# A change to a kernel

A Trainium2 kernel in raw Bass. Each change is traced through the code before it is run; then its result is given, and at the end why.

## The inputs

From the reference program:

~~~python
kernel_name = 'mk_prb_d1_jaxref_r8_f050e0'
~~~

The reference program's inputs, by name, type and shape:

~~~text
L0_attn_x: float32 [2, 1024, 128]
L0_attn_Wq: float32 [128, 128]
L0_attn_Wk: float32 [128, 128]
L0_attn_Wv: float32 [128, 128]
L0_attn_g_scale: float32 []
L0_ffn_g1: float32 [128]
L0_ffn_g2: float32 [128]
L0_ffn_wq: float32 [128, 128]
L0_ffn_wk: float32 [128, 32]
L0_ffn_wv: float32 [128, 32]
L0_ffn_wo: float32 [128, 128]
L0_ffn_gate: float32 [128, 4]
L0_ffn_w1: float32 [4, 128, 384]
L0_ffn_w2: float32 [4, 384, 128]
L0_ffn_w3: float32 [4, 128, 384]
~~~

## The kernel

This version passes the check below. Parts that the changes do not touch are left out, as marked.

~~~python
from contextlib import ExitStack
import concourse.bass as bass
from concourse import mybir
F32 = mybir.dt.float32
BF16 = mybir.dt.bfloat16
ALU = mybir.AluOpType
ACT = mybir.ActivationFunctionType
AX = mybir.AxisListType
ds = bass.ds
P = 128
BATCH, SEQ, DIM = 2, 1024, 128
TILES = BATCH * SEQ // P
SEQ_TILES = SEQ // P
CT = 4
CHUNKS = TILES // CT
CHUNK = CT * P
HEADS, KV_HEADS, HD = 16, 4, 8
GROUP = 4
GROUPS = HEADS // GROUP
ITERS = BATCH * GROUPS
PARTS = 4
HEAD_COLS = PARTS * HD
WINDOW = 3 * HD
TERMS = 3 * WINDOW
BIAS_ROW = 96
Q_WINDOWS, K_WINDOWS = (0, 0, HD), (0, HD, 0)
QK_HEADS = 2 * HEADS
ROPE_HEADS = HEADS + KV_HEADS
QK_COLS, ROPE_COLS, V_COLS = 2 * DIM, ROPE_HEADS * HD, DIM + KV_HEADS * HD
EXPERTS, HIDDEN = 4, 384
HT = HIDDEN // P
LN_EPS, RMS_EPS, NORM_EPS = 1e-5, 1.1920928955078125e-07, 1e-12
MASKED = -1e30
BIG = 3e38
BANK = 512
SLOT = 2 * BANK
COS_STEPS = [(j, h, 1) for j in range(SEQ_TILES) for h in range(GROUP)]
CAUSAL_STEPS = ([(j, h, 1) for j in range(4) for h in range(GROUP)]
                + [(j, h, 2) for j in (4, 5) for h in (0, 2)] + [(6, 0, 4), (7, 0, 4)])
STEPS = len(COS_STEPS) + len(CAUSAL_STEPS)
MAX_PIECES = [(t, p) for t in range(SEQ_TILES) for p in range(1 + t // 4)]
COS_JOBS = ([("out_causal", 0, 0), ("out_causal", 1, 0)]
            + [("max", h, n) for h in (0, 1) for n in range(len(MAX_PIECES))] + [("neg_max", 0, 0)]
            + [("max", h, n) for h in (2, 3) for n in range(len(MAX_PIECES))] + [("neg_max", 1, 0)])
CAUSAL_JOBS = [("cos", 0, 0), ("cos", 1, 0), ("out_cos", 0, 0), ("out_cos", 1, 0), ("key", 0, 0), ("query", 0, 0)]
MAX_STEPS = 26
COS_ISSUED = ([0, 0, 0, 1, 2] + [2 + -(-(len(COS_JOBS) - 3) * (i + 1) // MAX_STEPS) for i in range(MAX_STEPS)]
              + [len(COS_JOBS)])
CAUSAL_ISSUED = [1, 2, 2, 2, 2, 2, 3, 4, 5] + [6] * (len(CAUSAL_STEPS) - 9)
JOBS = len(COS_JOBS) + len(CAUSAL_JOBS)
FIRST_JOBS = 4
assert STEPS % 2 == 0 and JOBS % 2 == 0 and FIRST_JOBS % 2 == 0
TILE_CREDIT = 2 * SEQ_TILES
RES_CREDIT = 3
LAID = {"q_cos": 48 * GROUP, "k_cos": 48 * GROUP, "query0": 96, "query1": 96, "key": 48, "neg_max0": 16, "neg_max1": 16}
def build(nc, x, wq_cos, wk_cos, wv_cos, g_scale, g1, g2, wq, wk, wv, wo, gate, w1, w2, w3,
          cos_table, sin_table, out):
    ctx = ExitStack()
    with ctx:
        def sb(name, shape, dt=F32):
            return ctx.enter_context(nc.sbuf_tensor(name, shape, dt))
        def sem(name):
            return ctx.enter_context(nc.semaphore(name))
# ... lines 64 to 87 left out
        q_cos_t = sb("q_cos_t", [P, GROUP, SEQ], BF16)
        k_cos_t = sb("k_cos_t", [P, GROUP, SEQ], BF16)
        q_causal_t = sb("q_causal_t", [P, GROUP, SEQ], BF16)
        k_causal_t = sb("k_causal_t", [P, SEQ], BF16)
# ... lines 92 to 102 left out
        room = probs[:, :, :, :].rearrange("p a h s -> p (a h s)")
        def part(start, size):
            return room[:, start:start + size]
        xn_stage = part(0, CHUNK)
# ... lines 107 to 126 left out
        ps = ctx.enter_context(nc.psum_tensor("ps", [P, 8, BANK], F32))
        acc = ps[:, 4:6, :]
        aux = [ps[:, 6 + i, :] for i in range(2)]
        aux_b = [a.bitcast(BF16) for a in aux]
        def slot(n):
            return ps[:, 2 * (n % 2):2 * (n % 2) + 2, :].rearrange("p b n -> p (b n)")
        s_x = [sem(f"x_landed{i}") for i in range(CHUNKS)]
        s_wqkv, s_small, s_w_rest, s_rope_t = sem("wqkv_landed"), sem("small_landed"), sem("rest_landed"), sem("tables_landed")
        s_const, s_clear, s_rows = sem("constants_made"), sem("buffers_cleared"), sem("rows_cleared")
        s_wscaled = sem("weights_scaled")
        s_dve0, s_stats, s_root0 = sem("dve_steps_stats"), sem("stats_made"), sem("roots_made")
        s_xn, s_xn_saved = sem("xn_staged"), sem("xn_saved")
        s_xt_ps, s_xt, s_proj = sem("xt_in_psum"), sem("xt_ready"), sem("projected")
        s_sq, s_vc, s_nsq, s_nroot = sem("squares_ready"), sem("v_copied"), sem("norm_squares_ready"), sem("norms_ready")
        s_dve1, s_rin, s_rope = sem("dve_steps_proj"), sem("rope_input_ready"), sem("rope_steps")
        s_again = sem("high_parts_again")
        s_hi, s_mid, s_res, s_lo = sem("high_parts"), sem("middle_parts"), sem("residues"), sem("low_parts")
        s_sc, s_pr = sem("scores_ready"), sem("probs_ready")
        s_pv, s_accfree = sem("key_tiles_used"), sem("acc_copied")
# ... lines 146 to 152 left out
        block = ctx.enter_context(nc.Block())
        def step_view(n, j, heads, causal):
            s = slot(n)
            if not causal or j < 4:
                return s[:, (j * P if causal else 0):SEQ].unsqueeze(1)
            width = SEQ - j * P
            if heads == 2:
                return s.rearrange("p (h n) -> p h n", h=2)[:, :, 0:width]
            return s[:, 0:heads * width].rearrange("p (h n) -> p h n", h=heads)
        @block.sync
        def _(sp):
            for c in range(CHUNKS):
                b, t0 = divmod(c * CT, SEQ_TILES)
                src = x[b, t0 * P:(t0 + CT) * P, :].rearrange("(t p) d -> p t d", p=P)
                dst = x_tok[:, c * CHUNK:(c + 1) * CHUNK].rearrange("p (t d) -> p t d", t=CT)
                sp.dma_start(dst, src).then_inc(s_x[c], 16)
            sp.dma_start(w_1[:, :, :], w1.rearrange("e i h -> i e h")).then_inc(s_w_rest, 16)
            sp.dma_start(w_3[:, :, :], w3.rearrange("e i h -> i e h")).then_inc(s_w_rest, 16)
            sp.dma_start(w_2[:, :, :], w2.rearrange("e (h i) d -> i (e h) d", i=P)).then_inc(s_w_rest, 16)
            sp.dma_start(w_o[:, :], wo).then_inc(s_w_rest, 16)
            sp.dma_start(w_gate[:, :], gate).then_inc(s_w_rest, 16)
            def lay_out(signal, src, dst, windows, heads):
                for h in heads:
                    for w, row in enumerate(windows):
                        sp.dma_start(dst[w * WINDOW:(w + 1) * WINDOW, h, :],
                                     parts_t[src][h * HEAD_COLS + row:h * HEAD_COLS + row + WINDOW, :])\
                          .then_inc(s_laid[signal], 16)
            def lay_out_cos(base):
                sp.wait_ge(s_free, base + 3)
                lay_out("q_cos", "q_cos", q_cos_t, Q_WINDOWS, range(GROUP))
                sp.wait_ge(s_free, base + 4)
                lay_out("k_cos", "k_cos", k_cos_t, K_WINDOWS, range(GROUP))
            sp.wait_ge(s_rows, 4)
            lay_out_cos(0)
            with sp.Fori(0, ITERS) as it:
                base = it * JOBS + FIRST_JOBS
                sp.wait_ge(s_free, base + 2)
                sp.wait_ge(s_sc, it * STEPS + 1)
                lay_out("key", "key", k_causal_t[:, :].unsqueeze(1), K_WINDOWS, range(1))
                lay_out("query0", "query", q_causal_t, Q_WINDOWS, (0, 1))
                lay_out("query1", "query", q_causal_t, Q_WINDOWS, (2, 3))
                for a in range(2):
                    sp.wait_ge(s_free, base + (COS_JOBS.index(("neg_max", a, 0)) + 3))
                    sp.dma_start(q_causal_t[BIAS_ROW:BIAS_ROW + 1, 2 * a:2 * a + 2, :], neg_max_t[:, a, :])\
                      .then_inc(s_laid[f"neg_max{a}"], 16)
                lay_out_cos(base + len(COS_JOBS))
            for name in ("q_cos", "k_cos"):
                sp.wait_ge(s_laid[name], (ITERS + 2) * LAID[name])
            for c in range(CHUNKS):
                b, t0 = divmod(c * CT, SEQ_TILES)
                dst = out[b, t0 * P:(t0 + CT) * P, :].rearrange("(t p) d -> p t d", p=P)
                sp.wait_ge(s_f3["y_used"], (c + 1) * EXPERTS + 2)
                sp.dma_start(dst, x_tok[:, c * CHUNK:(c + 1) * CHUNK].rearrange("p (t d) -> p t d", t=CT))\
                  .then_inc(s_f3["stored"], 16)
            sp.wait_ge(s_f3["stored"], 16 * CHUNKS)
        @block.gpsimd
        def _(pool):
# ... lines 210 to 216 left out
                                   base=0, pattern=[[-1, P]], channel_multiplier=1).then_inc(s_const, 1)
            pool.affine_select(out=mask_q[:, :], in_=mask_q[:, :], compare_op=ALU.is_ge, fill=MASKED,
                               base=0, pattern=[[-1, P]], channel_multiplier=1).then_inc(s_const, 1)
            pool.affine_select(out=mask_k[:, :], in_=mask_k[:, :], compare_op=ALU.is_ge, fill=MASKED,
                               base=0, pattern=[[1, P]], channel_multiplier=-1).then_inc(s_const, 1)
            pool.memset(v_cos_pad[:, :, :, HD:], 0.0).then_inc(s_clear, 1)
            pool.memset(v_causal_pad[:, :, HD:], 0.0).then_inc(s_clear, 1)
            pool.memset(neg_piece[:, :, :, :], BIG).then_inc(s_clear, 1)
            pool.memset(out_t[:, 1, :], 1.0).then_inc(s_clear, 1)
            pool.wait_ge(s_clear, 6)
            pool.memset(v_cos_pad[:, :, :, HD:HD + 1], 1.0).then_inc(s_clear, 1)
            pool.memset(v_causal_pad[:, :, HD:HD + 1], 1.0).then_inc(s_clear, 1)
            pool.wait_ge(s_rope_t, 32)
            with pool.Fori(0, CHUNKS) as c:
                pool.wait_ge(s_xn, CT * c + CT)
                pool.tensor_copy(xn[:, ds(c * CHUNK, CHUNK)], xn_stage).then_inc(s_xn_saved, 1)
                pool.wait_ge(s_rin, c + 1)
                pool.wait_ge(s_lo, 2 * c + 1)
                heads = CT * ROPE_HEADS
                table = ds((c % 2) * CT * HD, CT * HD)
                cos_c = cos_t[:, table].rearrange("p (t d) -> p t d", t=CT)
                sin_c = sin_t[:, table].rearrange("p (t d) -> p t d", t=CT)
# ... lines 239 to 249 left out
                pool.tensor_tensor(rope_a, rope_a, rope_b, ALU.add).then_inc(s_rope, 1)
                for n, (flat, count) in enumerate(((parts_cos, CT * QK_HEADS), (parts_rope, CT * ROPE_HEADS))):
                    pool.wait_ge(s_hi, 2 * c + (n + 1))
                    words = flat[:, ds(c * (count * HEAD_COLS), count * HEAD_COLS)].bitcast(F32)\
                        .rearrange("p (h w) -> p h w", w=HEAD_COLS // 2)
                    pool.tensor_copy(words[:, :, 3 * HD // 2:], words[:, :, 0:HD // 2]).then_inc(s_again, 1)
            with pool.Fori(0, ITERS) as it:
                b, g = it // GROUPS, it % GROUPS
                pool.wait_ge(s_pv, it * (2 * SEQ_TILES) + (TILE_CREDIT - SEQ_TILES))
# ... lines 259 to 269 left out
            pool.wait_ge(s_free, 2 + FIRST_JOBS + ITERS * JOBS + 2)
            with pool.Fori(0, CHUNKS) as c:
                b, t0 = c // 2, (c % 2) * CT
                pool.wait_ge(s_f1["t_ps"], c + 1)
# ... lines 274 to 286 left out
        def _(act):
            for n, (dst, src) in enumerate((
                    (w_qk[:, 0:128], wq_cos), (w_qk[:, 128:256], wk_cos), (w_qk[:, 256:384], wq),
                    (w_qk[:, 384:416], wk), (w_v[:, 0:128], wv_cos), (w_v[:, 128:160], wv))):
                act.dma_start(dst, src).then_inc(s_wqkv, 16)
            act.dma_start(g1_col[:, :], g1).then_inc(s_small, 16)
            act.dma_start(g2_col[:, :], g2).then_inc(s_small, 16)
            act.dma_start(g_col[:, :], g_scale).then_inc(s_small, 16)
            act.dma_start(cos_t[:, :], cos_table).then_inc(s_rope_t, 16)
            act.dma_start(sin_t[:, :], sin_table).then_inc(s_rope_t, 16)
            act.wait_ge(s_stats, 1)
            act.activation(roots[:, :, :], roots[:, :, :], ACT.Sqrt).then_inc(s_root0, 1)
            with act.Fori(0, CHUNKS) as c:
                act.wait_ge(s_xt_ps, c + 1)
                act.wait_ge(s_proj, c + 1)
                act.activation(xn_t, ps[:, 6, :], ACT.Copy).then_inc(s_xt, 1)
                act.wait_ge(s_proj, c + 2)
                act.wait_ge(s_nsq, c + 1)
                act.activation(squares.rearrange("p (t n) -> p t n", t=CT), ps[:, 0:CT, 0:QK_COLS],
                               ACT.Square).then_inc(s_sq, 1)
                v_ps = ps[:, 4:6, 0:2 * V_COLS].rearrange("p b (t n) -> p b t n", t=2)
                act.activation(v_cos[:, ds(c * CHUNK, CHUNK)].rearrange("p (b t n) -> p b t n", b=2, t=2),
                               v_ps[:, :, :, 0:DIM], ACT.Copy).then_inc(s_vc, 1)
                act.wait_ge(s_nsq, c + 2)
                act.activation(norms, norms, ACT.Sqrt).then_inc(s_nroot, 1)
                a_parts = parts_cos[:, ds(c * (CT * QK_HEADS * HEAD_COLS), CT * QK_HEADS * HEAD_COLS)]\
                    .rearrange("p (h s d) -> p h s d", s=PARTS, d=HD)
                r_parts = parts_rope[:, ds(c * (CT * ROPE_HEADS * HEAD_COLS), CT * ROPE_HEADS * HEAD_COLS)]\
                    .rearrange("p (h s d) -> p h s d", s=PARTS, d=HD)
                unit_h = unit.rearrange("p (h d) -> p h d", d=HD)
                rope_h = rope_a.rearrange("p (h d) -> p h d", d=HD)
                act.wait_ge(s_res, 3 * c + (RES_CREDIT + 1))
                act.activation(a_parts[:, :, 0, :], unit_h, ACT.Copy).then_inc(s_hi, 1)
                act.wait_ge(s_rope, 4 * c + 4)
                act.activation(r_parts[:, :, 0, :], rope_h, ACT.Copy).then_inc(s_hi, 1)
                act.wait_ge(s_res, 3 * c + (RES_CREDIT + 2))
                act.activation(a_parts[:, :, 1, :], unit_h, ACT.Copy).then_inc(s_mid, 1)
                act.wait_ge(s_res, 3 * c + (RES_CREDIT + 3))
                act.activation(r_parts[:, :, 1, :], rope_h, ACT.Copy).then_inc(s_mid, 1)
            with act.Fori(0, ITERS) as it:
                for n, (j, h, heads) in enumerate(COS_STEPS + CAUSAL_STEPS):
                    causal = n >= len(COS_STEPS)
                    tile = j + SEQ_TILES * causal
                    if h == 0:
                        act.wait_ge(s_pv, it * (2 * SEQ_TILES) + (tile - 1 + TILE_CREDIT))
                    act.wait_ge(s_sc, it * STEPS + (n + 2))
                    first = j * P if causal else 0
                    act.activation(probs[:, j % 2, h:h + heads, first:SEQ], step_view(n, j, heads, causal),
                                   ACT.Exp).then_inc(s_pr, 1)
            with act.Fori(0, CHUNKS) as c:
                act.wait_ge(s_f1["t_ps"], c + 2)
                act.wait_ge(s_f1["wo"], c + 1)
# ... lines 339 to 343 left out
            act.activation(sum_sq[:, :], sum_sq[:, :], ACT.Sqrt).then_inc(s_f2["root"], 1)
            with act.Fori(0, CHUNKS) as c:
                act.wait_ge(s_f2["t_ps"], c + 1)
                act.wait_ge(s_f2["gate"], c + 1)
# ... lines 348 to 351 left out
            act.activation(g_exp[:, :, :], logits[:, :, :], ACT.Exp).then_inc(s_f2["exp"], 1)
            with act.Fori(0, CHUNKS) as c:
                for k in range(EXPERTS * HT):
                    act.wait_ge(s_f3["up"], c * (EXPERTS * HT) + (k + 1))
# ... lines 356 to 358 left out
        def _(dve):
            step0 = [0]
            def link(ins):
                step0[0] += 1
                ins.then_inc(s_dve0, 1)
                dve.wait_ge(s_dve0, step0[0])
            for s, n in ((s_proj, 1), (s_nsq, 1), (s_lo, 1), (s_res, RES_CREDIT), (s_sc, 1), (s_pr, 2), (s_pv, TILE_CREDIT),
                         (s_free, 2), (s_accfree, 1), (s_f1["t_ps"], 1), (s_f1["wo"], 1), (s_f1["x1"], 1),
                         (s_f1["ssq"], 1), (s_f2["gate"], 1), (s_f2["t"], 1), (s_f2["logits"], 1),
                         (s_f3["h"], 2), (s_f3["y"], 2), (s_f3["y_used"], 2)):
                dve.sem_inc(s, n)
            for name, n in LAID.items():
                dve.sem_inc(s_laid[name], n)
            for t in (q_cos_t, k_cos_t, q_causal_t):
                dve.memset(t[64:P, :, :], 0.0).then_inc(s_rows, 1)
            dve.memset(k_causal_t[64:P, :], 0.0).then_inc(s_rows, 1)
            dve.wait_ge(s_rows, 4)
            dve.memset(k_causal_t[BIAS_ROW:BIAS_ROW + 1, :], 1.0).then_inc(s_clear, 1)
            dve.memset(parts_rope[:, TILES * ROPE_HEADS * HEAD_COLS:], 0.0).then_inc(s_clear, 1)
            for t in range(TILES):
                dve.wait_ge(s_x[t // CT], 16)
                ins = dve.bn_stats(stat[:, t, :], x_tok[:, t * DIM:(t + 1) * DIM])
            link(ins)
            dve.tensor_tensor(s_mean[:, :], stat[:, :, 1], stat[:, :, 4], ALU.add).then_inc(s_dve0, 1)
            dve.tensor_tensor(s_diff[:, :], stat[:, :, 1], stat[:, :, 4], ALU.subtract).then_inc(s_dve0, 1)
            step0[0] += 2
            link(dve.tensor_tensor(s_var[:, :], stat[:, :, 2], stat[:, :, 5], ALU.add))
# ... lines 386 to 394 left out
            dve.wait_ge(s_wqkv, 96)
            dve.wait_ge(s_small, 48)
            dve.tensor_scalar(w_qk[:, 256:384], w_qk[:, 256:384], g1_col[:, :], float(HD) ** -0.5,
                              ALU.mult, ALU.mult).then_inc(s_wscaled, 1)
            dve.tensor_scalar(w_qk[:, 384:416], w_qk[:, 384:416], g1_col[:, :], None, ALU.mult).then_inc(s_wscaled, 1)
            dve.tensor_scalar(w_v[:, DIM:V_COLS], w_v[:, DIM:V_COLS], g1_col[:, :], None, ALU.mult)\
               .then_inc(s_wscaled, 1)
            dve.wait_ge(s_root0, 1)
            link(dve.reciprocal(scales[:, :, :], roots[:, :, :]))
            with dve.Fori(0, CHUNKS) as c:
                for t in range(CT):
                    dve.tensor_scalar(xn_stage[:, t * DIM:(t + 1) * DIM],
                                      x_tok[:, ds(c * CHUNK + t * DIM, DIM)],
                                      s_mean[:, ds(c * CT + t, 1)], scales[:, 0, ds(c * CT + t, 1)],
                                      ALU.subtract, ALU.mult).then_inc(s_xn, 1)
                r1 = scales[:, 1, ds(c * CT, CT)]
                dve.wait_ge(s_sq, c + 1)
                dve.tensor_reduce(norms, squares.rearrange("p (h d) -> p h d", d=HD), AX.X, ALU.add)\
                   .then_inc(s_nsq, 1)
                dve.tensor_tensor(rope_in.rearrange("p (t n) -> p t n", t=CT), ps[:, 0:CT, QK_COLS:QK_COLS + ROPE_COLS],
                                  r1.unsqueeze(2).to_broadcast([P, CT, ROPE_COLS]), ALU.mult).then_inc(s_rin, 1)
                v_ps = ps[:, 4:6, 0:2 * V_COLS].rearrange("p b (t n) -> p b t n", t=2)
                dve.wait_ge(s_vc, c + 1)
                dve.tensor_tensor(v_causal[:, ds(c * (CT * KV_HEADS * HD), CT * KV_HEADS * HD)]
                                  .rearrange("p (b t n) -> p b t n", b=2, t=2), v_ps[:, :, :, DIM:V_COLS],
# ... lines 420 to 424 left out
                dve.reciprocal(inv_norms, norms).then_inc(s_dve1, 1)
                dve.wait_ge(s_dve1, 4 * c + 3)
                inv_q = inv_norms.rearrange("p (t h) -> p t h", t=CT)[:, :, 0:HEADS]
                dve.tensor_scalar(inv_q, inv_q, g_col[:, :], None, ALU.mult).then_inc(s_dve1, 1)
                dve.wait_ge(s_dve1, 4 * c + 4)
                dve.tensor_tensor(unit.rearrange("p (t h d) -> p t h d", t=CT, d=HD),
                                  ps[:, 0:CT, 0:QK_COLS].rearrange("p t (h d) -> p t h d", d=HD),
                                  inv_norms.rearrange("p (t h) -> p t h", t=CT).unsqueeze(3)
                                  .to_broadcast([P, CT, QK_HEADS, HD]), ALU.mult).then_inc(s_res, 1)
                a_parts = parts_cos[:, ds(c * (CT * QK_HEADS * HEAD_COLS), CT * QK_HEADS * HEAD_COLS)]\
                    .rearrange("p (h s d) -> p h s d", s=PARTS, d=HD)
                r_parts = parts_rope[:, ds(c * (CT * ROPE_HEADS * HEAD_COLS), CT * ROPE_HEADS * HEAD_COLS)]\
                    .rearrange("p (h s d) -> p h s d", s=PARTS, d=HD)
                unit_h = unit.rearrange("p (h d) -> p h d", d=HD)
                rope_h = rope_a.rearrange("p (h d) -> p h d", d=HD)
                dve.wait_ge(s_hi, 2 * c + 1)
                dve.tensor_tensor(unit_h, unit_h, a_parts[:, :, 0, :], ALU.subtract).then_inc(s_res, 1)
                dve.wait_ge(s_hi, 2 * c + 2)
                dve.tensor_tensor(rope_h, rope_h, r_parts[:, :, 0, :], ALU.subtract).then_inc(s_res, 1)
                dve.wait_ge(s_mid, 2 * c + 1)
                dve.tensor_tensor(a_parts[:, :, 2, :], unit_h, a_parts[:, :, 1, :], ALU.subtract).then_inc(s_lo, 1)
                dve.wait_ge(s_mid, 2 * c + 2)
                dve.tensor_tensor(r_parts[:, :, 2, :], rope_h, r_parts[:, :, 1, :], ALU.subtract).then_inc(s_lo, 1)
                dve.wait_ge(s_lo, 2 * c + 3)
                dve.wait_ge(s_xn_saved, c + 1)
            def empty_slot(base, index, kind, a, b, it):
                k = index % 2
                dve.wait_ge(s_fill, base + (index + 1))
                if kind in ("cos", "query", "key"):
                    name = ("q_cos", "k_cos")[a] if kind == "cos" else kind
                    rows = HEAD_COLS if kind == "key" else P
                    for signal in ("query0", "query1") if kind == "query" else (name,):
                        dve.wait_ge(s_laid[signal], (it + 1) * LAID[signal])
                    dve.tensor_copy(parts_t[name][0:rows, :], aux_b[k][0:rows, :]).then_inc(s_free, 1)
                elif kind == "neg_max":
                    dve.wait_ge(s_laid[f"neg_max{a}"], (it + 1) * LAID[f"neg_max{a}"])
                    dve.tensor_copy(neg_max_t[:, a, :], aux_b[k][0:2 * SEQ_TILES, 0:P]).then_inc(s_free, 1)
                elif kind == "max":
                    t, piece = MAX_PIECES[b]
                    width = min((t + 1) * P - piece * BANK, BANK)
                    dve.tensor_reduce(neg_piece[:, a, t, piece:piece + 1], aux[k][:, 0:width], AX.X, ALU.max,
                                      negate=True).then_inc(s_free, 1)
            def normalise(base, index, step, dst):
                k = index % 2
                o = aux[k].rearrange("p (t h d) -> p t h d", t=CT, h=GROUP)
                dve.wait_ge(s_fill, base + (index + 1))
                dve.reciprocal(recip[:, k, :, :], o[:, :, :, HD]).then_inc(s_norm, 1)
                dve.wait_ge(s_norm, step)
                dve.tensor_tensor(dst.rearrange("p (t h d) -> p t h d", t=CT, h=GROUP), o[:, :, :, 0:HD],
                                  recip[:, k, :, :].unsqueeze(3).to_broadcast([P, CT, GROUP, HD]),
                                  ALU.mult).then_inc(s_free, 1)
            def copy_acc(which, tiles_done):
                dve.wait_ge(s_pv, tiles_done)
                dve.tensor_copy(out_t[:, which, :], acc.rearrange("p b n -> p (b n)")).then_inc(s_accfree, 1)
            cols, half_cols = SEQ_TILES * 32, CT * 32
            for n, (kind, a) in enumerate((("cos", 0), ("cos", 1), ("key", 0), ("query", 0))):
                empty_slot(0, n, kind, a, 0, 0)
            with dve.Fori(0, ITERS) as it:
                base = it * JOBS
                tiles = it * (2 * SEQ_TILES)
                for n, (kind, a, b) in enumerate(COS_JOBS):
                    if kind == "out_causal":
                        normalise(base, FIRST_JOBS + n, it * 4 + (a + 1),
                                  att_causal[:, ds(it * cols + a * half_cols, half_cols)])
                    else:
                        empty_slot(base, FIRST_JOBS + n, kind, a, b, it)
                    if kind == "max" and b == len(MAX_PIECES) - 1:
                        dve.wait_ge(s_free, base + (FIRST_JOBS + n + 1 + 2))
                        dve.tensor_tensor(neg_max[:, a, :], neg_piece[:, a, :, 0], neg_piece[:, a, :, 1],
                                          ALU.min).then_inc(s_negmax, 1)
                for n, (kind, a, b) in enumerate(CAUSAL_JOBS):
                    if n == 2:
                        copy_acc(0, tiles + (SEQ_TILES + TILE_CREDIT))
# ... lines 498 to 501 left out
                    else:
                        empty_slot(base, index, kind, a, b, it + 1)
                copy_acc(1, tiles + (2 * SEQ_TILES + TILE_CREDIT))
            for a in range(2):
                normalise(ITERS * JOBS, FIRST_JOBS + a, ITERS * 4 + (a + 1),
                          att_causal[:, ITERS * cols + a * half_cols:ITERS * cols + (a + 1) * half_cols])
            with dve.Fori(0, CHUNKS) as c:
                chunk = ds(c * CHUNK, CHUNK)
                dve.wait_ge(s_f1["wo"], c + 2)
# ... lines 511 to 515 left out
                dve.tensor_reduce(sum_sq[:, ds(c * CT, CT)], f_stage.rearrange("p (t d) -> p t d", t=CT),
                                  AX.X, ALU.add).then_inc(s_f1["ssq"], 1)
            dve.wait_ge(s_f1["ssq"], CHUNKS + 1)
            dve.tensor_scalar(sum_sq[:, :], sum_sq[:, :], 1.0 / DIM, RMS_EPS, ALU.mult, ALU.add)\
               .then_inc(s_f2["ms"], 1)
            dve.wait_ge(s_f2["root"], 1)
            dve.reciprocal(s_var[:, :], sum_sq[:, :]).then_inc(s_f2["r2"], 1)
            dve.wait_ge(s_f2["r2"], 1)
            with dve.Fori(0, CHUNKS) as c:
                dve.wait_ge(s_f2["gate"], c + 1)
                dve.tensor_tensor(f_stage.rearrange("p (t d) -> p t d", t=CT),
# ... lines 527 to 530 left out
                dve.tensor_copy(logits[:, ds(c * CT, CT), :],
                                ps[:, 1, 0:CT * EXPERTS].rearrange("p (t e) -> p t e", t=CT)).then_inc(s_f2["logits"], 1)
            dve.wait_ge(s_f2["logits"], CHUNKS + 1)
            steps2 = [0]
            def link2(ins):
                steps2[0] += 1
                ins.then_inc(s_f2["dve"], 1)
                dve.wait_ge(s_f2["dve"], steps2[0])
# ... lines 539 to 544 left out
            pairs = [(i, j) for i in range(EXPERTS) for j in range(i + 1, EXPERTS)]
            for n, (i, j) in enumerate(pairs):
                ins = dve.tensor_tensor(g_cmp[:, n, :], g_exp[:, :, i], g_exp[:, :, j], ALU.is_ge)
            link2(ins)
            for n, (i, j) in enumerate(pairs):
                link2(dve.tensor_tensor(g_rank[:, :, j], g_rank[:, :, j], g_cmp[:, n, :], ALU.add))
                link2(dve.tensor_tensor(g_rank[:, :, i], g_rank[:, :, i], g_cmp[:, n, :], ALU.subtract))
# ... lines 552 to 557 left out
            link2(dve.tensor_tensor(comb[:, :].rearrange("p (t e) -> p t e", t=TILES), g_exp[:, :, :],
                                    g_max.unsqueeze(2).to_broadcast([P, TILES, EXPERTS]), ALU.mult))
            dve.wait_ge(s_f1["y"], CHUNKS)
            with dve.Fori(0, CHUNKS) as c:
                def add_expert(e):
                    dve.wait_ge(s_f3["y"], c * EXPERTS + (e + 3))
                    if e:
                        dve.wait_ge(s_f3["y_used"], c * EXPERTS + (e + 2))
                    for t in range(CT):
                        acc_t = x_tok[:, ds(c * CHUNK + t * DIM, DIM)]
                        ins = dve.scalar_tensor_tensor(
                            out=acc_t, in0=ps[:, 4 + e % 2, t * DIM:(t + 1) * DIM],
                            scalar=comb[:, ds(c * (CT * EXPERTS) + (t * EXPERTS + e), 1)], in1=acc_t,
                            op0=ALU.mult, op1=ALU.add)
                    ins.then_inc(s_f3["y_used"], 1)
# ... lines 573 to 578 left out
                        dve.tensor_tensor(hidden[e % 2][:, h, :], gated[k % 2], ps[:, 2 + k % 2, :], ALU.mult)\
                           .then_inc(s_f3["h"], 1)
                    if e:
                        add_expert(e - 1)
                add_expert(EXPERTS - 1)
        @block.tensor
        def _(pe):
            pe.wait_ge(s_const, 8)
            pe.wait_ge(s_wscaled, 3)
            with pe.Fori(0, CHUNKS) as c:
                pe.wait_ge(s_xn, CT * c + CT)
                for t in range(CT):
                    ins = pe.transpose(ps[:, 6, t * P:(t + 1) * P], xn_stage[:, t * DIM:(t + 1) * DIM], ident[:, :])
                ins.then_inc(s_xt_ps, 1)
                pe.wait_ge(s_xt, c + 1)
                pe.wait_ge(s_res, 3 * c + (RES_CREDIT - 2))
                for t in range(CT):
                    pe.matmul(ps[:, t, 0:QK_COLS + ROPE_COLS], xn_t[:, t * P:(t + 1) * P], w_qk[:, :],
                              start=True, stop=True)
                for t in range(CT):
                    v_out = ps[:, 4 + t // 2, (t % 2) * V_COLS:(t % 2 + 1) * V_COLS]
                    ins = pe.matmul(v_out, xn_t[:, t * P:(t + 1) * P], w_v[:, :], start=True, stop=True)
                ins.then_inc(s_proj, 1)
            pe.wait_ge(s_clear, 8)
            pe.wait_ge(s_again, 2 * CHUNKS)
            pe.wait_ge(s_lo, 2 * CHUNKS + 1)
            def aux_job(base, index, kind, a, b, batch, group):
                k = index % 2
                pe.wait_ge(s_free, base + (index + 1))
                if kind in ("cos", "query", "key"):
                    if kind == "cos":
                        flat, heads, first, step = parts_cos, QK_HEADS, a * HEADS, GROUP
                    elif kind == "query":
                        flat, heads, first, step = parts_rope, ROPE_HEADS, 0, GROUP
                    else:
                        flat, heads, first, step = parts_rope, ROPE_HEADS, HEADS, 1
                    for t in range(SEQ_TILES):
                        src = flat[:, ds(batch * (SEQ_TILES * heads * HEAD_COLS) + group * (step * HEAD_COLS)
                                         + (t * heads + first) * HEAD_COLS, P)]
                        ins = pe.transpose(aux_b[k][:, t * P:(t + 1) * P], src, ident_b[:, :])
                elif kind == "neg_max":
                    ins = pe.transpose(aux_b[k][0:2 * SEQ_TILES, 0:P],
                                       neg_max[:, 2 * a:2 * a + 2, :].rearrange("p h t -> p (h t)"), ident_b[:, :])
                elif kind == "max":
                    t, piece = MAX_PIECES[b]
                    width = min((t + 1) * P - piece * BANK, BANK)
                    last = piece == t // 4
                    ins = pe.matmul(aux[k][:, 0:width], q_causal_t[0:BIAS_ROW, a, t * P:(t + 1) * P],
                                    k_causal_t[0:BIAS_ROW, piece * BANK:piece * BANK + width], start=True, stop=True)
                    if last:
                        ins = pe.matmul(aux[k][:, width - P:width], ident_b[:, :], mask_q[:, :], start=False, stop=True,
                                        skip_group_check=True)
                else:
                    which = int(kind == "out_causal")
                    for t in range(CT):
                        lo = (a * CT + t) * P
                        ins = pe.transpose(aux[k][:, t * P:(t + 1) * P], out_t[:, which, lo:lo + P], ident[:, :])
                ins.then_inc(s_fill, 1)
            def scores(n, j, h, heads, causal):
                s = slot(n)
                for i in range(heads):
                    if causal:
                        width = SEQ - j * P
                        keys, queries = k_causal_t[:, j * P:(j + 1) * P], q_causal_t[:, h + i, :]
                        place = j * P if heads == 1 else (i * BANK if heads == 2 else i * width)
                    else:
                        width, place = SEQ, 0
                        keys, queries = k_cos_t[:, h, j * P:(j + 1) * P], q_cos_t[:, h, :]
                    done = 0
                    while done < width:
                        at = place + done
                        n_cols = min(width - done, BANK - at % BANK)
                        q0 = SEQ - width + done
                        first = at % BANK == 0 or i == 0 or heads == 2
                        ins = pe.matmul(s[:, at:at + n_cols], keys, queries[:, q0:q0 + n_cols], start=first,
                                        stop=True, skip_group_check=True)
                        if causal and done == 0:
                            ins = pe.matmul(s[:, at:at + P], ident_b[:, :], mask_k[:, :], start=False, stop=True,
                                            skip_group_check=True)
                        done += n_cols
                ins.then_inc(s_sc, 1)
            def values(j, quarter, causal):
                lo, hi = max(quarter * 256, j * P if causal else 0), (quarter + 1) * 256
                bank, at = divmod(lo, BANK)
                for h in range(GROUP):
                    v = v_causal_pad[:, j, :] if causal else v_cos_pad[:, j, h, :]
                    ins = pe.matmul(acc[32 * h:32 * h + 32, bank, at:at + hi - lo], v, probs[:, j % 2, h, lo:hi],
                                    start=(j == 0 and at == 0), stop=True, skip_group_check=True)
                return ins
            def score_step(n, it_first, exps, cos_laid):
                causal = len(COS_STEPS) <= n < STEPS
                j, h, heads = (COS_STEPS + CAUSAL_STEPS)[n % STEPS]
                if j == h == 0 and not causal:
                    pe.wait_ge(s_laid["q_cos"], it_first * LAID["q_cos"] + cos_laid * LAID["q_cos"])
                    pe.wait_ge(s_laid["k_cos"], it_first * LAID["k_cos"] + cos_laid * LAID["k_cos"])
                if j == 0 and causal and h in (0, 2):
                    name = f"neg_max{h // 2}"
                    pe.wait_ge(s_laid[name], it_first * LAID[name] + 2 * LAID[name])
                pe.wait_ge(s_pr, exps)
                scores(n, j, h, heads, causal)
            for n, (kind, a) in enumerate((("cos", 0), ("cos", 1), ("key", 0), ("query", 0))):
                aux_job(0, n, kind, a, 0, 0, 0)
            for n in range(2):
                score_step(n, 0, n + 1, 2)
            with pe.Fori(0, ITERS) as it:
                batch, group = it // GROUPS, it % GROUPS
                next_batch, next_group = ((it + 1) % ITERS) // GROUPS, ((it + 1) % ITERS) % GROUPS
                base = it * JOBS
                def next_job(n):
                    kind, a, b = (COS_JOBS + CAUSAL_JOBS)[n]
                    if kind == "out_causal":
# ... lines 690 to 692 left out
                    elif kind == "max" and b == 0 and a % 2 == 0:
                        if a == 0:
                            pe.wait_ge(s_laid["key"], (it + 2) * LAID["key"])
                        pe.wait_ge(s_laid[f"query{a // 2}"], (it + 2) * LAID[f"query{a // 2}"])
                    elif kind == "neg_max":
                        pe.wait_ge(s_negmax, it * GROUP + (2 * a + 2))
                    of_next = kind in ("cos", "key", "query")
                    aux_job(base, FIRST_JOBS + n, kind, a, b,
                            next_batch if of_next else batch, next_group if of_next else group)
                def value_quarter(j, quarter, causal, steps_done):
                    first = quarter == (j // 2 if causal else 0)
                    if first:
                        pe.wait_ge(s_pr, it * STEPS + (steps_done + 2))
                    if first and j == 0:
                        pe.wait_ge(s_vb if causal else s_va, it + 1)
                        pe.wait_ge(s_accfree, it * 2 + (1 + causal))
                    ins = values(j, quarter, causal)
                    if quarter == 3:
                        ins.then_inc(s_pv, 1)
                plan = COS_ISSUED + [len(COS_JOBS) + i for i in CAUSAL_ISSUED] + [JOBS, JOBS]
                tile_of = [step[0] + SEQ_TILES * (n >= len(COS_STEPS)) for n, step in enumerate(COS_STEPS + CAUSAL_STEPS)]
                tile_of += [2 * SEQ_TILES] * 2
                pending, issued = [], 0
# ... lines 716 to 731 left out
            for a in range(2):
                aux_job(ITERS * JOBS, FIRST_JOBS + a, "out_causal", a, 0, 0, 0)
            pe.wait_ge(s_w_rest, 80)
            with pe.Fori(0, CHUNKS) as c:
                pe.wait_ge(s_f1["staged"], c + 1)
                for t in range(CT):
# ... lines 738 to 741 left out
                for t in range(CT):
                    ins = pe.matmul(ps[:, 1, t * DIM:(t + 1) * DIM], att_stage_t[:, t * P:(t + 1) * P], w_o[:, :],
                                    start=True, stop=True)
                ins.then_inc(s_f1["wo"], 1)
            with pe.Fori(0, CHUNKS) as c:
                pe.wait_ge(s_f2["xs"], c + 1)
                pe.wait_ge(s_f2["t"], c + 1)
# ... lines 749 to 753 left out
                for t in range(CT):
                    ins = pe.matmul(ps[:, 1, t * EXPERTS:(t + 1) * EXPERTS], f_stage_t[:, t * P:(t + 1) * P],
                                    w_gate[:, :], start=True, stop=True)
                ins.then_inc(s_f2["gate"], 1)
            pe.wait_ge(s_f2["t"], CHUNKS + 1)
            pe.wait_ge(s_f2["logits"], CHUNKS + 1)
            with pe.Fori(0, CHUNKS) as c:
                def down(e):
                    pe.wait_ge(s_f3["h"], c * (EXPERTS * HT) + ((e + 1) * HT + 2))
                    pe.wait_ge(s_f3["y_used"], c * EXPERTS + (e + 1))
                    for t in range(CT):
                        for h in range(HT):
                            ins = pe.matmul(ps[:, 4 + e % 2, t * DIM:(t + 1) * DIM],
                                            hidden[e % 2][:, h, t * P:(t + 1) * P], w_2[:, e * HT + h, :],
                                            start=h == 0, stop=h == HT - 1)
                    ins.then_inc(s_f3["y"], 1)
# ... lines 770 to 780 left out
def kernel(**inputs):
# ... lines 782 to 788 left out
    sign = _np.where(_np.arange(HD) < HD // 2, -1.0, 1.0)
    def tiled(table):
        table = table.astype(_np.float32).reshape(SEQ_TILES, P, HD)
        return _np.ascontiguousarray(table.transpose(1, 0, 2).reshape(P, SEQ_TILES * HD))
# ... lines 793 to 803 left out
    for name, a in arrays.items():
        feeds[f"in_{name}"] = _np.ascontiguousarray(a)
        aps[name] = nc.dram_tensor(f"in_{name}", a.shape, _mybir.dt.float32, kind="ExternalInput").ap()
    result = nc.dram_tensor("out_dram", (BATCH, SEQ, DIM), _mybir.dt.float32, kind="ExternalOutput").ap()
# ... lines 808 to 810 left out
~~~

## The check

Each version is built for the chip and then run in the instruction-level simulator with its race detector on. The run must end, and the outputs must be finite and agree with the reference within bounds. A version can fail by a data race, a semaphore race, a deadlock, NaN or inf, wrong values, a read of memory that it has not written, or a refusal by the build. The simulator fills memory that was never written with NaN and refuses most reads of bytes that still belong to an earlier tile.

## Change 1, to the kernel above

~~~diff
--- before.py
+++ after.py
@@ -223,9 +223,17 @@
             pool.memset(v_causal_pad[:, :, HD:], 0.0).then_inc(s_clear, 1)
             pool.memset(neg_piece[:, :, :, :], BIG).then_inc(s_clear, 1)
             pool.memset(out_t[:, 1, :], 1.0).then_inc(s_clear, 1)
-            pool.wait_ge(s_clear, 6)
+            pool.wait_ge(s_clear, 5)
             pool.memset(v_cos_pad[:, :, :, HD:HD + 1], 1.0).then_inc(s_clear, 1)
             pool.memset(v_causal_pad[:, :, HD:HD + 1], 1.0).then_inc(s_clear, 1)
+            pool.wait_ge(s_clear, 7)
+            for n, t in enumerate((q_cos_t, k_cos_t, q_causal_t)):
+                pool.memset(t[64:P, :, :], 0.0).then_inc(s_rows, 1)
+                pool.wait_ge(s_rows, n + 1)
+            pool.memset(k_causal_t[64:P, :], 0.0).then_inc(s_rows, 1)
+            pool.wait_ge(s_rows, 4)
+            pool.memset(k_causal_t[BIAS_ROW:BIAS_ROW + 1, :], 1.0).then_inc(s_clear, 1)
+            pool.wait_ge(s_clear, 8)
             pool.wait_ge(s_rope_t, 32)
             with pool.Fori(0, CHUNKS) as c:
                 pool.wait_ge(s_xn, CT * c + CT)
@@ -296,10 +304,11 @@
             act.dma_start(sin_t[:, :], sin_table).then_inc(s_rope_t, 16)
             act.wait_ge(s_stats, 1)
             act.activation(roots[:, :, :], roots[:, :, :], ACT.Sqrt).then_inc(s_root0, 1)
-            with act.Fori(0, CHUNKS) as c:
+            def copy_xt(c):
                 act.wait_ge(s_xt_ps, c + 1)
                 act.wait_ge(s_proj, c + 1)
                 act.activation(xn_t, ps[:, 6, :], ACT.Copy).then_inc(s_xt, 1)
+            def project_chunk(c, more):
                 act.wait_ge(s_proj, c + 2)
                 act.wait_ge(s_nsq, c + 1)
                 act.activation(squares.rearrange("p (t n) -> p t n", t=CT), ps[:, 0:CT, 0:QK_COLS],
@@ -317,12 +326,18 @@
                 rope_h = rope_a.rearrange("p (h d) -> p h d", d=HD)
                 act.wait_ge(s_res, 3 * c + (RES_CREDIT + 1))
                 act.activation(a_parts[:, :, 0, :], unit_h, ACT.Copy).then_inc(s_hi, 1)
+                if more:
+                    copy_xt(c + 1)
                 act.wait_ge(s_rope, 4 * c + 4)
                 act.activation(r_parts[:, :, 0, :], rope_h, ACT.Copy).then_inc(s_hi, 1)
                 act.wait_ge(s_res, 3 * c + (RES_CREDIT + 2))
                 act.activation(a_parts[:, :, 1, :], unit_h, ACT.Copy).then_inc(s_mid, 1)
                 act.wait_ge(s_res, 3 * c + (RES_CREDIT + 3))
                 act.activation(r_parts[:, :, 1, :], rope_h, ACT.Copy).then_inc(s_mid, 1)
+            copy_xt(0)
+            with act.Fori(0, CHUNKS - 1) as c:
+                project_chunk(c, more=True)
+            project_chunk(CHUNKS - 1, more=False)
             with act.Fori(0, ITERS) as it:
                 for n, (j, h, heads) in enumerate(COS_STEPS + CAUSAL_STEPS):
                     causal = n >= len(COS_STEPS)
@@ -369,11 +384,6 @@
                 dve.sem_inc(s, n)
             for name, n in LAID.items():
                 dve.sem_inc(s_laid[name], n)
-            for t in (q_cos_t, k_cos_t, q_causal_t):
-                dve.memset(t[64:P, :, :], 0.0).then_inc(s_rows, 1)
-            dve.memset(k_causal_t[64:P, :], 0.0).then_inc(s_rows, 1)
-            dve.wait_ge(s_rows, 4)
-            dve.memset(k_causal_t[BIAS_ROW:BIAS_ROW + 1, :], 1.0).then_inc(s_clear, 1)
             dve.memset(parts_rope[:, TILES * ROPE_HEADS * HEAD_COLS:], 0.0).then_inc(s_clear, 1)
             for t in range(TILES):
                 dve.wait_ge(s_x[t // CT], 16)
@@ -401,12 +411,13 @@
                .then_inc(s_wscaled, 1)
             dve.wait_ge(s_root0, 1)
             link(dve.reciprocal(scales[:, :, :], roots[:, :, :]))
-            with dve.Fori(0, CHUNKS) as c:
+            def stage_xn(c):
                 for t in range(CT):
                     dve.tensor_scalar(xn_stage[:, t * DIM:(t + 1) * DIM],
                                       x_tok[:, ds(c * CHUNK + t * DIM, DIM)],
                                       s_mean[:, ds(c * CT + t, 1)], scales[:, 0, ds(c * CT + t, 1)],
                                       ALU.subtract, ALU.mult).then_inc(s_xn, 1)
+            def project_chunk(c, more):
                 r1 = scales[:, 1, ds(c * CT, CT)]
                 dve.wait_ge(s_sq, c + 1)
                 dve.tensor_reduce(norms, squares.rearrange("p (h d) -> p h d", d=HD), AX.X, ALU.add)\
@@ -431,6 +442,10 @@
                                   ps[:, 0:CT, 0:QK_COLS].rearrange("p t (h d) -> p t h d", d=HD),
                                   inv_norms.rearrange("p (t h) -> p t h", t=CT).unsqueeze(3)
                                   .to_broadcast([P, CT, QK_HEADS, HD]), ALU.mult).then_inc(s_res, 1)
+                if more:
+                    dve.wait_ge(s_xn_saved, c + 1)
+                    dve.wait_ge(s_xt_ps, c + 1)
+                    stage_xn(c + 1)
                 a_parts = parts_cos[:, ds(c * (CT * QK_HEADS * HEAD_COLS), CT * QK_HEADS * HEAD_COLS)]\
                     .rearrange("p (h s d) -> p h s d", s=PARTS, d=HD)
                 r_parts = parts_rope[:, ds(c * (CT * ROPE_HEADS * HEAD_COLS), CT * ROPE_HEADS * HEAD_COLS)]\
@@ -446,7 +461,6 @@
                 dve.wait_ge(s_mid, 2 * c + 2)
                 dve.tensor_tensor(r_parts[:, :, 2, :], rope_h, r_parts[:, :, 1, :], ALU.subtract).then_inc(s_lo, 1)
                 dve.wait_ge(s_lo, 2 * c + 3)
-                dve.wait_ge(s_xn_saved, c + 1)
             def empty_slot(base, index, kind, a, b, it):
                 k = index % 2
                 dve.wait_ge(s_fill, base + (index + 1))
@@ -477,8 +491,14 @@
                 dve.wait_ge(s_pv, tiles_done)
                 dve.tensor_copy(out_t[:, which, :], acc.rearrange("p b n -> p (b n)")).then_inc(s_accfree, 1)
             cols, half_cols = SEQ_TILES * 32, CT * 32
-            for n, (kind, a) in enumerate((("cos", 0), ("cos", 1), ("key", 0), ("query", 0))):
-                empty_slot(0, n, kind, a, 0, 0)
+            stage_xn(0)
+            with dve.Fori(0, CHUNKS - 1) as c:
+                project_chunk(c, more=True)
+            for n in range(2):
+                empty_slot(0, n, "cos", n, 0, 0)
+            project_chunk(CHUNKS - 1, more=False)
+            empty_slot(0, 2, "key", 0, 0, 0)
+            empty_slot(0, 3, "query", 0, 0, 0)
             with dve.Fori(0, ITERS) as it:
                 base = it * JOBS
                 tiles = it * (2 * SEQ_TILES)
@@ -585,11 +605,12 @@
         def _(pe):
             pe.wait_ge(s_const, 8)
             pe.wait_ge(s_wscaled, 3)
-            with pe.Fori(0, CHUNKS) as c:
+            def transpose_xn(c):
                 pe.wait_ge(s_xn, CT * c + CT)
                 for t in range(CT):
                     ins = pe.transpose(ps[:, 6, t * P:(t + 1) * P], xn_stage[:, t * DIM:(t + 1) * DIM], ident[:, :])
                 ins.then_inc(s_xt_ps, 1)
+            def project_chunk(c):
                 pe.wait_ge(s_xt, c + 1)
                 pe.wait_ge(s_res, 3 * c + (RES_CREDIT - 2))
                 for t in range(CT):
@@ -599,9 +620,6 @@
                     v_out = ps[:, 4 + t // 2, (t % 2) * V_COLS:(t % 2 + 1) * V_COLS]
                     ins = pe.matmul(v_out, xn_t[:, t * P:(t + 1) * P], w_v[:, :], start=True, stop=True)
                 ins.then_inc(s_proj, 1)
-            pe.wait_ge(s_clear, 8)
-            pe.wait_ge(s_again, 2 * CHUNKS)
-            pe.wait_ge(s_lo, 2 * CHUNKS + 1)
             def aux_job(base, index, kind, a, b, batch, group):
                 k = index % 2
                 pe.wait_ge(s_free, base + (index + 1))
@@ -676,8 +694,21 @@
                     pe.wait_ge(s_laid[name], it_first * LAID[name] + 2 * LAID[name])
                 pe.wait_ge(s_pr, exps)
                 scores(n, j, h, heads, causal)
-            for n, (kind, a) in enumerate((("cos", 0), ("cos", 1), ("key", 0), ("query", 0))):
-                aux_job(0, n, kind, a, 0, 0, 0)
+            transpose_xn(0)
+            with pe.Fori(0, CHUNKS - 1) as c:
+                project_chunk(c)
+                transpose_xn(c + 1)
+            pe.wait_ge(s_again, 2 * 2)
+            pe.wait_ge(s_lo, 2 * 2 + 1)
+            pe.wait_ge(s_xt, CHUNKS)
+            for n in range(2):
+                aux_job(0, n, "cos", n, 0, 0, 0)
+            project_chunk(CHUNKS - 1)
+            pe.wait_ge(s_clear, 8)
+            pe.wait_ge(s_again, 2 * CHUNKS)
+            pe.wait_ge(s_lo, 2 * CHUNKS + 1)
+            aux_job(0, 2, "key", 0, 0, 0, 0)
+            aux_job(0, 3, "query", 0, 0, 0, 0)
             for n in range(2):
                 score_step(n, 0, n + 1, 2)
             with pe.Fori(0, ITERS) as it:
~~~

### Trace

1. Hunks in order.
 - Pool prologue: `s_clear` wait 6 becomes 5; memsets of rows 64..127 of `q_cos_t`, `k_cos_t`, `q_causal_t`, `k_causal_t` (`s_rows`) and of the bias row (`s_clear`) arrive.
 - ACT: the chunk body splits into `copy_xt` and `project_chunk`; `copy_xt(c + 1)` moves into chunk c (bank 6, `xn_t`, `s_xt`); chunk 3 is peeled.
 - DVE prologue: the same memsets and the wait on `s_rows` leave.
 - DVE chunks: `stage_xn(c + 1)` moves into chunk c after `unit`; the wait on `s_xn_saved` moves; the cos `empty_slot` calls go before chunk 3.
 - PE: `transpose_xn` and `project_chunk` split; cos aux jobs (banks 6, 7) go before `project_chunk(3)`; the final waits follow it.

2. Count of `s_clear`. Before: Pool 4 + DVE 2 = 6, Pool 2 more, 8. Now DVE gives only the `parts_rope` tail, so 4 + 1 = 5, then 7 after the two one-column memsets, then the bias row makes 8. Each threshold is the total of everything issued so far, so no subset can meet it. PE's `pe.wait_ge(s_clear, 8)` stays reachable. DVE's memset depends on nothing from Pool, so no cycle starts here.

3. Row clearing. `pool.memset(t[64:P, :, :], 0.0)` is SBUF, legal on Pool. Could row 96 be cleared after being set to 1.0? `pool.wait_ge(s_rows, 4)` stands between the two. The Trainium skill's GPSIMD page warns that consecutive Pool instructions are no barrier between cores; here a completion wait is present, and only the core owning 96..111 is involved. SP's `sp.wait_ge(s_rows, 4)` precedes every layout DMA into rows 64..71 and the later bias DMA into row 96. Each of the four increments is needed for 4.

4. `xn_stage` reuse. Stage 0 gives `s_xn` = 4. PE transposes, `s_xt_ps` = 1; Pool copies, `s_xn_saved` = 1. In chunk 0 DVE waits `s_xn_saved` 1 and `s_xt_ps` 1, then writes stage 1. Middle: chunk 1 waits for 2 and 2, giving `s_xn` = 12. Last: chunk 2 waits for 3 and 3, giving 16. Both readers are covered.
 The removed closing wait for chunk 3 leaves a question: may ACT's `Exp` write `probs`, which holds `xn_stage`, before Pool has copied chunk 3? Pool's copy precedes its own `s_again` increments 7 and 8, each Q7 core runs its queue in order, and an instruction completes only when all cores are done. PE waits for `s_again` 8 before any score, and ACT waits for `s_sc` 2, where the credit supplies only 1. Ordered.

5. Bank 6 and `xn_t`. PE's `transpose_xn(c + 1)` comes after `project_chunk(c)`, which waited for `s_xt` c+1, so ACT has read bank 6. ACT's `copy_xt(c + 1)` overwrites `xn_t` after `s_proj` c+2; with credit 1 that is `project_chunk(c)` finished. For c = 0: `s_xt_ps` 2 and `s_proj` 2. For c = 2: 4 and 4.

6. Banks 0..5 under an earlier next projection. `project_chunk(1)` waits for `s_res` 4, credit 3 plus `unit(0)`. Before `unit(0)` DVE read `rope_in` and `v_causal` from PSUM, and had waited for `s_sq` and `s_vc`, so ACT's reads are done. The next values are 7 and 10: `unit(1)`, `unit(2)`. Closed for all four chunks.

7. What newly overlaps. ACT's `squares` of chunk c+1 may now run while DVE is on the low parts of chunk c. `squares` is guarded by `s_nsq` c+2, its only printed reader. Would it share bytes with `unit` or `rope_a`? The offsets are in lines left out (107 to 126). The same holds for `xn_stage` against the other scratch, though `xn_stage` is `part(0, CHUNK)`; this stays unseen. `rope_a` for chunk c+1 is held by Pool's `s_lo` 2c+3, and `rope_in` by the chain `s_rope`, `s_hi` 2c+2, DVE.

8. Early cos jobs. `pe.wait_ge(s_again, 4)` and `pe.wait_ge(s_lo, 5)` cover two per chunk for chunks 0 and 1, with `s_lo` credit 1. Job a=1 reads up to column (7*32+16)*32+128 = 7808, while two chunks are 8192 columns. High, middle and low parts are all behind `s_lo` 5, since each low waits for `s_mid`; the repeat is behind `s_again`. Chunks 2 and 3 write columns from 8192 on.
 Bank 6 was read by `copy_xt(3)`: `pe.wait_ge(s_xt, CHUNKS)` is 4. Job 0 uses bank 6, job 1 bank 7, and `project_chunk(3)` uses 0..5, so DVE's copies collide with no printed PE write.

9. Slot counters. `s_free` starts at 2; jobs 0 and 1 need 1 and 2. DVE waits for `s_fill` 1 and 2, raising `s_free` to 3 and 4. SP's `lay_out_cos(0)` waits for those. Job 2 (key) needs 3, job 3 needs 4. Indices match the old order on both engines.

10. Deadlock search. At the end of the loop, PE needs `s_xt` 4, which is ACT in chunk 2 after the high part of `unit(2)`; that needs PE's `transpose_xn(3)`, needing `stage_xn(3)`, which DVE issues straight after `unit(2)` with `s_xn_saved` 3. Pool gives that at the start of its trip 2, after `s_hi` 4, which ACT gives in chunk 1 after `copy_xt(2)`. Then DVE finishes chunk 2, waits for `s_fill`, and PE fills without needing chunk 2's low parts. `project_chunk(3)` has `s_res` 10. ACT and DVE then meet at `s_proj` 5 and `s_sq` 4. Every wait points to earlier work.

11. Score start. `score_step` with `s_pr` credit 2 does not guard banks 0..3, but `pe.wait_ge(s_lo, 9)` is still ahead of it, and `unit(3)` is behind that. Peeled calls pass Python integers to `ds`, as `aux_job(0, ...)` already does with batch 0. `project_chunk(3)` copies no further `xn_t`, and the four `s_xt` are already given.

12. Weighing. No fault found in the printed lines. The riskiest new access is DVE's early overwrite of `xn_stage`, closed by `dve.wait_ge(s_xn_saved, c + 1)` and `dve.wait_ge(s_xt_ps, c + 1)`; next is bank 6 reuse, closed by `pe.wait_ge(s_xt, CHUNKS)`. The remaining doubt is unseen scratch aliasing, which would be a data race. The forecast is a pass.

Verdict before the run: it passes the check (chance of passing: 88 in 100).

### Result

The version passed the check.

## Why change 1 passed

A near version failed with a data race:

~~~text
RaceCondition: Serialization hazard (Pool instruction with Q7 core 4 writing SBUF partitions 64-79 then Pool instruction with Q7 core 0 writing SBUF partitions 64-79): the earlier instruction is Pool instruction #19 and engine Pool is only synchronized with Pool instructions through #17 when the current instruction issues; two Q7 cores both reading, or both writing, the same 16 SBUF partitions at the same time can corrupt data and hang the Pool engine (seen on trn2 hardware). Make the Pool engine wait for the earlier instruction's completion before it issues the current one.
Earlier instruction:
[cut]
~~~

From that version to this one:

~~~diff
--- before.py
+++ after.py
@@ -227,9 +227,12 @@
             pool.memset(v_cos_pad[:, :, :, HD:HD + 1], 1.0).then_inc(s_clear, 1)
             pool.memset(v_causal_pad[:, :, HD:HD + 1], 1.0).then_inc(s_clear, 1)
+            pool.wait_ge(s_clear, 7)
+            for n, t in enumerate((q_cos_t, k_cos_t, q_causal_t)):
+                pool.memset(t[64:P, :, :], 0.0).then_inc(s_rows, 1)
+                pool.wait_ge(s_rows, n + 1)
             pool.memset(k_causal_t[64:P, :], 0.0).then_inc(s_rows, 1)
-            for t in (q_cos_t, k_cos_t, q_causal_t):
-                pool.memset(t[64:P, :, :], 0.0).then_inc(s_rows, 1)
             pool.wait_ge(s_rows, 4)
             pool.memset(k_causal_t[BIAS_ROW:BIAS_ROW + 1, :], 1.0).then_inc(s_clear, 1)
+            pool.wait_ge(s_clear, 8)
             pool.wait_ge(s_rope_t, 32)
             with pool.Fori(0, CHUNKS) as c:
@@ -307,4 +310,5 @@
                 act.activation(xn_t, ps[:, 6, :], ACT.Copy).then_inc(s_xt, 1)
             def project_chunk(c, more):
+                act.wait_ge(s_proj, c + 2)
                 act.wait_ge(s_nsq, c + 1)
                 act.activation(squares.rearrange("p (t n) -> p t n", t=CT), ps[:, 0:CT, 0:QK_COLS],
~~~

The easiest place to break is Pool's move from operands starting at partition 0 to operands starting at partition 64. A Pool instruction's Q7 cores are counted from its operand's start partition, so core 4 of a start-0 memset and core 0 of `t[64:P]` both write partitions 64-79. The rule comes from the message: Pool must wait for the earlier instruction before another core writes the same 16 partitions. The Trainium skill's GPSIMD page supports the need for a wait, since consecutive Pool instructions are not a barrier between cores.

The near version ran from the two one-column memsets straight into `pool.memset(k_causal_t[64:P, :], 0.0)`. Its pair is likely the `v_causal_pad` column memset, #19, and that one; synchronisation only through #17 fits the earlier `s_clear` wait. Here `pool.wait_ge(s_clear, 7)` needs all seven increments (six Pool, one DVE) first.

Two more waits cover later shifts: `pool.wait_ge(s_rows, 4)` before the bias row, where core 2 and then core 0 write 96-111, and `pool.wait_ge(s_clear, 8)` before the start-0 copies of the loop. Removing either one alone is not run. Before the change these clears ran on DVE.

On a chip. No chip run of this version is shown, and a pass in the simulator leaves that open.

The trace in hindsight. The pass was foreseen, but the decisive Pool hazard was not named: step 2 checks `s_clear` 7 only as a count, and step 12 ranks `xn_stage` as riskiest. Step 3 is false in "only the core owning 96..111 is involved": counted from the start partition, core 2 of `k_causal_t[64:P, :]` and core 0 of the bias-row memset both write 96-111, so two cores are involved. The wait it cites does order them. The recounted values in steps 4 to 6 and 8 to 10 hold, such as 7808 against 8192 columns and `s_res` 4, 7, 10. Step 7 rested on left-out scratch offsets; the pass settles that doubt for the simulator only.

To carry over. When memsets move to Pool with operands starting at partition 64 or 96, recount the Q7 cores from each operand's start and check for a completion wait wherever consecutive Pool instructions put different cores on the same 16 partitions.
